# A change to a kernel

A Trainium2 kernel in raw Bass. Each change is traced through the code before it is run; then its result is given, and at the end why.

## The inputs

From the reference program:

~~~python
kernel_name = 'mk_adj_ffn_d1_adj_r2_523c96'
~~~

The reference program's inputs, by name, type and shape:

~~~text
x: float32 [4096, 512]
adj: float32 [4096, 4096]
L0_gnn_key: float32 [4096, 512]
L0_gnn_value: float32 [4096, 512]
L0_gnn_Wq: float32 [512, 512]
L0_gnn_bq: float32 [512]
L0_gnn_Wk: float32 [512, 512]
L0_gnn_bk: float32 [512]
L0_gnn_Wv: float32 [512, 512]
L0_gnn_bv: float32 [512]
L0_gnn_Wm: float32 [512, 512]
L0_gnn_bm: float32 [512]
L0_ffn_Wg: float32 [512, 8]
L0_ffn_bg: float32 [8]
L0_ffn_We: float32 [8, 512, 512]
L0_ffn_be: float32 [8, 512]
~~~

## The kernel

This version passes the check below. Parts that the changes do not touch are left out, as marked.

~~~python
from contextlib import ExitStack
import concourse.bass as bass
from concourse import mybir
F32 = mybir.dt.float32
F16 = mybir.dt.float16
U32 = mybir.dt.uint32
ALU = mybir.AluOpType
ACT = mybir.ActivationFunctionType
AX_X = mybir.AxisListType.X
P = 128
NEG = -1e9
THRESHOLD = 1e-5
EPS = 1e-5
WS = 16.0
def graph_attention_moe_kernel(nc, x, adj, keyT, valueT, Wq, bq, Wk, bk, Wv, bv, WmT, bm, Wg, bg, WeT, be, outs):
    N, D = x.shape
    E = WeT.shape[0]
    KC = D // P
    T = N // P
    GT = D // P
    G = T // GT
    GW = GT * P
    CW = 512
    C = N // CW
    MT = CW // P
    HALVES = len(outs)
    TH = T // HALVES
    NH = N // HALVES
    REGION = TH + 1
# ... lines 30 to 40 stand in the diff
    ADJ, PTR, SB, LAG = 4, 4, 4, 2
# ... lines 42 to 55 stand in the diff
            return ctx.enter_context(nc.sbuf_tensor(name, shape, dt))
        def sem(name):
            return ctx.enter_context(nc.semaphore(name))
        key_region = sb("key_region", [P, 2 * KC * N], F16)
        val_region = sb("val_region", [P, 2 * T * D], F16)
        work = sb("work", [P, WORK], F32)
# ... lines 62 to 65 left out
        raw = val_region[:, 0:8 * KC * D].bitcast(F32).rearrange("p (w k d) -> p w k d", w=4, k=KC)
        wq_raw, wk_raw, wv_raw, wmT_raw = (raw[:, i] for i in range(4))
        w_split = val_region[:, 8 * KC * D:16 * KC * D].rearrange("p (w h k d) -> p w h k d", w=4, h=2, k=KC)
        wq, wk, wv, wmT = (w_split[:, i] for i in range(4))
        taken = [0]
        def carve(words):
            at = taken[0]
            taken[0] += words
            assert taken[0] <= WORK, taken
            return work[:, at:at + words]
        foldA = carve(KC * D).bitcast(F16).rearrange("p (h k d) -> p h k d", h=2, k=KC)
        foldV = carve(KC * D).bitcast(F16).rearrange("p (h k d) -> p h k d", h=2, k=KC)
        key_in = carve(KC * GW).rearrange("p (k n) -> p k n", k=KC)
        val_in = carve(KC * GW).rearrange("p (k n) -> p k n", k=KC)
        x_in = carve(GT * D).rearrange("p (t d) -> p t d", t=GT)
        vT = carve(KC * GW).bitcast(F16).rearrange("p (h k n) -> p h k n", h=2, k=KC)
        xnT = carve(KC * GW).bitcast(F16).rearrange("p (h k n) -> p h k n", h=2, k=KC)
        r_junk = carve(D)
        q_out = carve(KC * GW).bitcast(F16).rearrange("p (t h k n) -> p t h k n", t=GT, h=2, k=KC)
        g_row = carve(D)
# ... lines 86 to 89 left out
        taken[0] = 0
        w = carve(N)
        p_split = carve(N).bitcast(F16).rearrange("p (c h n) -> p c (h n)", c=C, h=2)
        adj_in = carve(ADJ * CW).rearrange("p (c n) -> p c n", c=ADJ)
        pT = carve(PTR * MT * P).bitcast(F16).rearrange("p (b f n) -> p b f n", b=PTR, f=2 * MT)
# ... lines 95 to 110 stand in the diff
        k_real = q1_words[0:1, BLOCKS * E:BLOCKS * E + BLOCKS]
        is_spare = q1_words[0:1, BLOCKS * E + BLOCKS:BLOCKS * E + 2 * BLOCKS]
        later = q1_words[:, 0:P]
        passed = q1_words[:, P:P + 2 * E].rearrange("p (i e) -> p i e", i=2)
        assert BLOCKS * (E + 2) <= KC * P
        taken[0] = 0
        be_all = carve(E * D).rearrange("p (e d) -> p e d", e=E)
        tokT = carve(YB * KC * P).bitcast(F16).rearrange("p (b h k n) -> p b h k n", b=YB, h=2, k=KC)
        y_tmp = carve(2 * D).rearrange("p (b d) -> p b d", b=2)
        assert taken[0] <= 12288
# ... lines 121 to 130 stand in the diff
        c_row = sb("c_row", [P, D], F32)
        bq_col = sb("bq_col", [P, KC], F32)
        bk_col = sb("bk_col", [P, KC], F32)
        bv_col = sb("bv_col", [P, KC], F32)
        bq_split = sb("bq_split", [P, KC, 2], F16)
        bg_all = sb("bg_all", [P, E], F32)
        wg = sb("wg", [P, KC, E], F32)
        wg_split = sb("wg_split", [P, KC, 2 * E], F16)
# ... lines 139 to 166 left out
        picked = sb("picked", [P, E], F16)
        tri = sb("tri", [P, P], F32)
        tri_half = sb("tri_half", [P, P], F16)
        ones_half = sb("ones_half", [P, P], F16)
        row_ids = sb("row_ids", [P, TH], F32)
        pad_row = sb("pad_row", [P, ROW], F32)
        region_start = sb("region_start", [P, E], F32)
        next_slot = sb("next_slot", [P, E], F32)
        slots_after = [words[:, :].rearrange("p (t e) -> p t e", t=TH) for words in (tri, ones)]
# ... lines 176 to 185 left out
        iota_k = sb("iota_k", [1, BLOCKS], F32)
        block_no = sb("block_no", [P, 2], F32)
        tab_f = sb("tab_f", [1, 2, BLOCKS], F32)
        pad_at = sb("pad_at", [1, HALVES, E], U32)
        tab_row = sb("tab_row", [1, HALVES * BLOCKS], U32)
        tab_expert = sb("tab_expert", [1, HALVES * BLOCKS], U32)
        overlaps = sb("overlaps", [P, HALVES], U32)
# ... lines 193 to 195 left out
        tok_ids = sb("tok_ids", [P, TOKS], U32)
        tok_gates = sb("tok_gates", [P, TOKS], F32)
        tok_id = lambda b: tok_ids[:, b:b + 1]
        tok_gate = lambda b: tok_gates[:, b:b + 1]
        ps = ctx.enter_context(nc.psum_tensor("ps", [P, 8, 512], F32))
# ... lines 201 to 208 left out
        y_bank = lambda b: ps[:, b, :]
        tokT_bank = lambda b: ps[:, 5 + 2 * b, :]
        q_dram = nc.dram_tensor("q_scratch", (T, P, 2 * KC * P), F16, kind="Internal").ap()
        slots = [nc.dram_tensor(f"slots{h}", ((DUMMY + 1) * P, ROW), F32, kind="Internal").ap() for h in range(HALVES)]
        x_tiles = x.rearrange("(t p) d -> t p d", p=P)
        x_groups = x.rearrange("(t p) d -> p t d", p=P)
        keyT_v = keyT.rearrange("(k p) n -> p k n", p=P)
        valueT_v = valueT.rearrange("(k p) n -> p k n", p=P)
# ... lines 217 to 222 stand in the diff
        w_hi = sem("w_hi")
        w_lo = sem("w_lo")
        b_scaled = sem("b_scaled")
        b_hi = sem("b_hi")
# ... lines 227 to 257 left out
        proj_hi = sem("proj_hi")
        proj_lo = sem("proj_lo")
        q_stored = sem("q_stored")
        q_loaded = sem("q_loaded")
        q1_loaded = sem("q1_loaded")
        adj_loaded = [sem(f"adj_loaded{c}") for c in range(ADJ)]
# ... lines 264 to 308 left out
        slotted = sem("slotted")
        slotted_last = sem("slotted_last")
        tables_step = sem("tables_step")
# ... lines 312 to 317 stand in the diff
        tokT_mm = sem("tokT_mm")
        tokT_hi = sem("tokT_hi")
        tokT_lo = sem("tokT_lo")
        y_mm = sem("y_mm")
        y_biased = sem("y_biased")
# ... lines 323 to 339 stand in the diff
                return self.first >= back
            def beside(self, back):
                return self.has(back) and OF_HALF[self.first - back] == self.h
            def ahead(self):
                return Step(self.first + AHEAD)
        steps = [Step(s) for s in range(SEQ)]
        lead, rest = steps[:LEAD], steps[LEAD:]
        block = ctx.enter_context(nc.Block())
        @block.sync
        def _(sp):
# ... lines 350 to 359 left out
            def load_group(g):
                sp.dma_start(val_in, valueT_v[:, :, bass.ds(g * GW, GW)]).then_inc(val_loaded, 16)
                sp.dma_start(x_in, x_groups[:, bass.ds(g * GT, GT), :]).then_inc(x_loaded, 16)
                sp.dma_start(key_in, keyT_v[:, :, bass.ds(g * GW, GW)]).then_inc(key_loaded, 16)
            load_group(0)
            with sp.Fori(0, G - 1) as g:
                sp.wait_ge(val_lo, g + 1)
                sp.dma_start(val_in, valueT_v[:, :, bass.ds(g * GW + GW, GW)]).then_inc(val_loaded, 16)
                sp.wait_ge(xnT_mm, g * GT + GT)
                sp.wait_ge(r_done, g * GT + GT)
                sp.dma_start(x_in, x_groups[:, bass.ds(g * GT + GT, GT), :]).then_inc(x_loaded, 16)
                sp.wait_ge(key_lo, g + 1)
                sp.dma_start(key_in, keyT_v[:, :, bass.ds(g * GW + GW, GW)]).then_inc(key_loaded, 16)
                sp.wait_ge(proj_lo, g * 8 + 8)
                sp.dma_start(q_dram[bass.ds(g * GT, GT)].rearrange("t p f -> p t f"),
# ... lines 375 to 380 left out
            for c in range(ADJ):
                sp.dma_start(adj_in[:, c, :], adj_tiles[0, :, c * CW:(c + 1) * CW]).then_inc(adj_loaded[c], 16)
# ... lines 383 to 387 left out
            def settle():
                sp.sem_inc(wait_passed_sp, 1)
            def residual_io(t, h):
                sp.wait_ge(x1_done, t + 1)
                settle()
                sp.dma_start(x_res, x_tiles[t + 1]).then_inc(xres_loaded, 16)
                sp.dma_start(out_tiles[h][t - h * TH], x1_out).then_inc(x1_stored, 16)
            def adjacency(t, c):
                sp.wait_ge(s_read, t * C + c - ADJ + 1)
                settle()
                sp.dma_start(adj_in[:, c % ADJ, :], adj_tiles[t, :, c * CW:(c + 1) * CW]).then_inc(adj_loaded[c % ADJ], 16)
            def turn_probs(t, c):
                sp.wait_ge(p_lo, t * C + c + 1)
                settle()
                if not (is0(t) and c < PTR):
                    sp.wait_ge(pv_mm, t * C + c - PTR + 1)
                settle()
                sp.dma_start_transpose(pT[:, c % PTR, :, :], p_split[:, c, :]).then_inc(pT_loaded[c % PTR], 16)
            def turn_rows(t):
# ... lines 407 to 419 stand in the diff
                adjacency(t, 7)
                for c in range(ADJ, C):
                    turn_probs(t - 1, c)
                    if not last and c < C - 1:
# ... lines 424 to 434 stand in the diff
                    at = sp.value_load(pad_at[0:1, h, e:e + 1], min_val=0, max_val=(DUMMY - 1) * P)
                    sp.dma_start(slots[h][bass.ds(at, P), :], pad_row[:, :]).then_inc(padded[h], 16)
            for c in range(ADJ, C):
                adjacency(0, c)
            for c in range(ADJ):
                adjacency(1, c)
            attend_io(1)
            with sp.Fori(2, TH + 2) as t:
                attend_io(t, 0)
# ... lines 444 to 458 stand in the diff
                sp.dma_start(be_all[:, e, :], be[e:e + 1, :].to_broadcast([P, D])).then_inc(we_loaded[e], 16)
            sp.wait_ge(padded[0], 16 * E)
            for b in range(RING):
                sp.wait_ge(y_added[b], PRIMED)
            sp.wait_ge(slotted, 32 * TH)
            sp.wait_ge(s_read, T * C)
            sp.wait_ge(tables_done, 1)
            for c in range(5):
# ... lines 467 to 472 stand in the diff
            for c in range(5, C):
                turn_probs(T - 1, c)
                load_bias(c)
# ... lines 476 to 482 left out
            load_block(lead[3])
            expert_ready(0)
            sp.wait_ge(pv_mm, T * C)
            load_block(lead[4])
            load_block(lead[5])
            sp.wait_ge(x1_done, T)
            sp.dma_start(out_tiles[1][TH - 1], x1_out).then_inc(x1_stored, 16)
            for st in lead[6:9]:
                load_block(st)
# ... lines 492 to 494 left out
            for st in lead[9:13]:
                load_block(st)
            expert_ready(2)
            for st in lead[13:16]:
                load_block(st)
            expert_ready(3)
            for st in lead[16:19]:
                load_block(st)
            expert_ready(4)
# ... lines 504 to 515 stand in the diff
            sp.wait_ge(slotted_last, 32)
            sp.wait_ge(padded[1], 16 * E)
            for st in rest:
                load_block(st)
            for b in range(RING):
                sp.wait_ge(y_added[b], 16 * len(range(b, SEQ, RING)) + PRIMED)
        @block.gpsimd
        def _(pool):
# ... lines 524 to 537 left out
            for dst, step, n, base, per_row in ((pad_row[:, D:D + 1], 0, 1, NH, 1), (block_no[:, :], -2, 2, 0, 1), (row_ids[:, :], P, TH, 0, 1),
                                                (iota_k[:, :], 1, BLOCKS, 0, 0), (region_start[:, :], REGION * P, E, 0, 0)):
# ... lines 540 to 542 left out
            for h in range(HALVES):
                for q in range(4):
                    rows = P // 4
                    part = slice(q * rows, (q + 1) * rows)
                    nc.gpsimd.dma_start(outs[h][NH + q * rows:NH + (q + 1) * rows, :], pad_row[part, 0:D]
                                        ).then_inc(y_added[8 * h + 2 * q], 16)
                    nc.gpsimd.dma_start(slots[h][DUMMY * P + q * rows:DUMMY * P + (q + 1) * rows, :], pad_row[part, :]
                                        ).then_inc(y_added[8 * h + 2 * q + 1], 16)
            with pool.Fori(0, G) as g:
                pool.wait_ge(var_done, g + 1)
                nc.gpsimd.tensor_tensor(rstd[:, :], var_eps[:, :], neg_half[:, :], ALU.pow).then_inc(rstd_done, 1)
            def settle():
                pool.sem_inc(wait_passed_pool, 1)
            def inverse_deviation(t):
                pool.wait_ge(yvar_done, t + 1)
                settle()
                nc.gpsimd.tensor_tensor(rstd[:, 0:1], var_eps[:, 0:1], neg_half[:, 0:1], ALU.pow).then_inc(yrstd_done, 1)
            def scatter_row(t, h, i):
                done, before = (slotted_last, 0) if isl(t, T) else (slotted, t * 32)
                if i:
                    pool.wait_ge(done, before + 16)
# ... lines 564 to 570 stand in the diff
                settle()
                nc.gpsimd.indirect_dma_start(
                    out=slots[h], out_offset=bass.IndirectOffsetOnAxis(ap=where[:, i:i + 1], axis=0),
                    in_=row, in_offset=None).then_inc(done, 16)
# ... lines 575 to 577 left out
            with pool.Fori(0, TH) as t:
                inverse_deviation(t)
                scatter_rows(t, 0)
            with pool.Fori(TH, T - 2) as t:
# ... lines 582 to 585 left out
            def add_block(st):
                pool.wait_ge(y_scaled, st.count())
                settle()
                if any(st.beside(back) for back in range(1, BEHIND)):
                    k = st.at - st.h * BLOCKS
                    overlap = pool.value_load(overlaps[k:k + 1, st.h:st.h + 1], min_val=0, max_val=16)
                behind = next((back for back in range(BEHIND, 2 * BEHIND) if st.beside(back)), None)
                if behind:
                    pool.wait_ge(y_added[(st.first - behind) % RING], st.added(behind))
                    settle()
                for back in range(1, BEHIND):
                    if st.beside(back):
                        pool.wait_ge(y_added[(st.first - back) % RING], overlap + (st.added(back) - 16))
                        settle()
                nc.gpsimd.indirect_dma_start(
                    out=outs[st.h], out_offset=bass.IndirectOffsetOnAxis(ap=tok_id(st.b16), axis=0),
                    in_=y_out[:, st.b8, :], in_offset=None, compute_op=ALU.add).then_inc(y_added[st.b8], 16)
            for b in range(RING):
                pool.wait_ge(y_added[b], PRIMED)
                settle()
            pool.wait_ge(x1_stored, 16 * TH)
            pool.wait_ge(overlaps_done, 1)
            for st in lead:
# ... lines 609 to 614 left out
            pool.wait_ge(overlaps_done, 2)
# ... lines 616 to 618 left out
        def _(act):
# ... lines 620 to 664 left out
            def absolute(t, c):
# ... lines 666 to 668 left out
                nc.scalar.activation(w[:, c * CW:(c + 1) * CW], s_adj[:, c % 2, :], ACT.Abs).then_inc(abs_done, 1)
            def exponent(t, c):
# ... lines 671 to 677 left out
                if not is0(t):
                    act.wait_ge(pT_loaded[c % PTR], (t - 1) * 16 * (C // PTR) + 16 * (c // PTR + 1))
                nc.scalar.activation(p_split[:, c, 0:CW], w[:, c * CW:(c + 1) * CW], ACT.Exp,
# ... lines 681 to 684 left out
            def settle():
                act.sem_inc(wait_passed_act, 1)
            def load_piece(i, q):
                nc.scalar.dma_start(we_stage, weT_parts[i, :, q // 2, q % 2, :]).then_inc(piece_loaded, 16)
            def store_piece(i, q):
                act.wait_ge(piece_lo, i * PIECES + q + 1)
                settle()
                nc.scalar.dma_start(we_dram[i, :, q * 2 * WP:(q + 1) * 2 * WP],
                                    we_halves.rearrange("p h o -> p (h o)")).then_inc(piece_stored, 16)
            def piece_high(i, q):
                act.wait_ge(piece_loaded, i * (PIECES * 16) + (q + 1) * 16)
                if not (is0(i) and q == 0):
# ... lines 697 to 702 left out
            def attend(t, routes, splits=False, stores=False):
                last = isl(t, T)
                for c in range(4):
                    exponent(t - 1, c)
                if stores:
# ... lines 708 to 722 left out
                absolute(t, 3)
                if last:
                    load_expert(2)
                if splits:
# ... lines 727 to 733 stand in the diff
                absolute(t, 5)
                if splits:
                    store_piece(t - 2, 1)
# ... lines 737 to 741 left out
                    load_piece(t - 2, 3)
                if routes and not last:
                    gap_exponent(t - 2)
# ... lines 745 to 752 stand in the diff
            def gap_exponent(t):
                act.wait_ge(gate_step, t * GATE_STEPS + 6)
                nc.scalar.activation(egap[:, :], gap[:, :], ACT.Exp).then_inc(egap_done, 1)
            attend(1, False)
            attend(2, True, True)
            with act.Fori(3, TH + 2) as t:
                attend(t, True, True, True)
            attend(TH + 2, True, stores=True)
            with act.Fori(TH + 3, T - 1) as t:
# ... lines 762 to 765 left out
                exponent(T - 1, c)
                if c == 3:
                    gap_exponent(T - 3)
# ... lines 769 to 778 stand in the diff
                if st.has(RING):
                    act.wait_ge(y_added[st.b8], st.added(RING))
                nc.scalar.activation(y_out[:, st.b8, :], y_tmp[:, st.b2, :], ACT.Copy,
                                     scale=tok_gate(st.b16)).then_inc(y_scaled, 1)
            for b in range(PTR):
                act.wait_ge(pT_loaded[b], 16 * 2 * T)
            for st in lead[:AHEAD]:
                block_hi(st)
            for st in lead:
                block_hi(st.ahead())
                block_gate(st)
                if st.first == 0:
                    split_rows(T - 1)
# ... lines 792 to 797 left out
            for st in rest:
                if st.first + AHEAD < SEQ:
# ... lines 800 to 802 left out
        def _(dve):
            def settle():
                dve.sem_inc(wait_passed, 1)
            nc.vector.memset(ones[:, :], 1.0).then_inc(ones_ready, 1)
            dve.wait_ge(ones_ready, 1)
            def split_weights(pairs, first):
                for o in range(KC):
                    for i, (dst, src) in enumerate(pairs):
                        dve.wait_ge(w_hi, first + 2 * o + i + 1)
                        nc.vector.scalar_tensor_tensor(dst[:, 1, o, :], src[:, o, :], WS, dst[:, 0, o, :],
                                                       ALU.mult, ALU.subtract).then_inc(w_lo, 1)
# ... lines 814 to 830 left out
            nc.vector.tensor_tensor(bq_split[:, :, 1], bq_col[:, :], bq_split[:, :, 0], ALU.subtract).then_inc(bias_cols_wide, 1)
# ... lines 832 to 834 left out
            nc.vector.scalar_tensor_tensor(wg_split[:, :, E:2 * E], wg[:, :, :], WS, wg_split[:, :, 0:E],
                                           ALU.mult, ALU.subtract).then_inc(wg_lo, 1)
            def split_values(g):
                dve.wait_ge(val_hi, g + 1)
                nc.vector.tensor_tensor(vT[:, 1], val_in, vT[:, 0], ALU.subtract).then_inc(val_lo, 1)
            for i in range(2 * KC):
                dve.wait_ge(fold_hi, i + 1)
                f = foldA if i < KC else foldV
                nc.vector.scalar_tensor_tensor(f[:, 1, i % KC, :], ps[:, i, :], 1.0 / WS, f[:, 0, i % KC, :],
                                               ALU.mult, ALU.subtract).then_inc(fold_out, 1)
# ... lines 845 to 868 left out
            def normalize(g):
                dve.wait_ge(rstd_done, g + 1)
                for s in range(GT):
                    nc.vector.tensor_scalar(x_in[:, s, :], x_in[:, s, :], moments[:, s, 0:1], rstd[:, s:s + 1],
                                            ALU.subtract, ALU.mult).then_inc(xn_done, 1)
            def project(g, last=False):
                def turned(s):
                    dve.wait_ge(xnT_hi, g * GT + s + 1)
                    nc.vector.tensor_tensor(xnT[:, 1, :, s * P:(s + 1) * P],
                                            tr_bank(s).rearrange("p (k n) -> p k n", k=KC),
                                            xnT[:, 0, :, s * P:(s + 1) * P], ALU.subtract).then_inc(xnT_lo, 1)
# ... lines 880 to 887 left out
                for s in range(GT):
                    dve.wait_ge(proj_hi, g * 8 + s + 1)
                    nc.vector.tensor_tensor(v[:, 1, g * GT + s, :], mm_bank(s), v[:, 0, g * GT + s, :],
                                            ALU.subtract).then_inc(proj_lo, 1)
# ... lines 892 to 896 left out
                nc.vector.tensor_copy(r_all[:, bass.ds(g * GT, GT)], r_tmp[:, :]).then_inc(r_kept, 1)
                for j in range(KC):
                    dve.wait_ge(proj_hi, g * 8 + 4 + j + 1)
                    nc.vector.scalar_tensor_tensor(q_out[:, :, 1, j, :],
                                                   mm_bank(j).rearrange("p (t n) -> p t n", t=GT),
                                                   u_col[:, j:j + 1], q_out[:, :, 0, j, :],
                                                   ALU.add, ALU.subtract).then_inc(proj_lo, 1)
                    if j == 0 and not last:
                        split_values(g + 1)
                    if j == (0 if last else 1):
                        dve.wait_ge(key_hi, g + 1)
                        nc.vector.tensor_tensor(kT[:, g, 1], key_in,
                                                kT[:, g, 0], ALU.subtract).then_inc(key_lo, 1)
# ... lines 910 to 921 left out
            def row_consts(t):
                nc.vector.tensor_copy(r_cur[:, :], r_all[:, bass.ds(t, 1)]).then_inc(rcur_done, 1)
                dve.wait_ge(rcur_done, t + 1)
            def times_adj(t, c):
                dve.wait_ge(s_mm, t * C + c + 1)
                dve.wait_ge(adj_loaded[c % ADJ], t * 16 * (C // ADJ) + 16 * (c // ADJ + 1))
                nc.vector.scalar_tensor_tensor(s_adj[:, c % 2, :], s_bank(c), r_cur[:, :], adj_in[:, c % ADJ, :],
                                               ALU.add, ALU.mult).then_inc(s_read, 1)
            def mask(t, c):
                dve.wait_ge(abs_done, t * C + c + 1)
                masked = w[:, c * CW:(c + 1) * CW]
                nc.vector.tensor_scalar(masked, masked, THRESHOLD * SS, NEG * SS, ALU.is_lt, ALU.mult).then_inc(mask_done, 1)
                dve.wait_ge(mask_done, t * C + c + 1)
                settle()
# ... lines 936 to 943 left out
            def low_half(t, c):
                dve.wait_ge(p_hi, t * C + c + 1)
                nc.vector.tensor_tensor(p_split[:, c, CW:2 * CW], prob[:, c % 2, :], p_split[:, c, 0:CW],
                                        ALU.subtract).then_inc(p_lo, 1)
# ... lines 948 to 956 left out
            def residual(t):
# ... lines 958 to 960 left out
                if not is0(t):
                    dve.wait_ge(x1_stored, t * 16)
                nc.vector.scalar_tensor_tensor(x1_out, o_last if isl(t, T) else o_bank, inv_sum[:, :], x_res, ALU.mult,
# ... lines 964 to 970 left out
            def route_stats(t):
# ... lines 972 to 974 left out
                settle()
                nc.vector.bn_aggr(moments[:, 0, :], stats[:, 0, :]).then_inc(ymom_done, 1)
                dve.wait_ge(ymom_done, t + 1)
# ... lines 978 to 983 stand in the diff
                                        ALU.subtract, ALU.mult).then_inc(yn_done, 1)
# ... lines 985 to 991 stand in the diff
                n = [first]
                def step(ins):
                    n[0] += 1
# ... lines 995 to 997 left out
            def route_top2(t):
# ... lines 999 to 1002 left out
                settle()
                step(nc.vector.scalar_tensor_tensor(logits[:, :], gate_bank[:, E:2 * E], 1.0 / WS, logits_hi[:, :],
                                                    ALU.mult, ALU.add))
                settle()
                step(nc.vector.max(top8[:, :], logits[:, :]))
                settle()
                step(nc.vector.max_index(top_idx[:, :], top8[:, :], logits[:, :]))
                step(nc.vector.tensor_copy(top_idx_f[:, :], top_idx[:, :]))
                step(nc.vector.tensor_tensor(gap[:, :], top8[:, 1:2], top8[:, 0:1], ALU.subtract))
            def route_gates(t):
                gates = gate_last if isl(t, T) else gate
                step = stepper(gate_step, t, GATE_STEPS, 6)
                dve.wait_ge(egap_done, t + 1)
                if isl(t, T - 1):
                    dve.wait_ge(slotted, t * 32)
# ... lines 1018 to 1024 left out
            def route_slots(t, h):
# ... lines 1026 to 1033 left out
                nc.vector.tensor_copy(slots_after[h][:, bass.ds(t - h * TH, 1), :],
                                      next_slot[:, :].rearrange("p (a e) -> p a e", a=1))
                step(nc.vector.tensor_copy((slots_last if isl(t, T) else slots_u)[:, :], slots_f[:, :]))
# ... lines 1037 to 1049 left out
            def sum_blocks(h):
# ... lines 1051 to 1054 left out
                if h:
                    dve.wait_ge(slotted, 32 * (T - 1))
# ... lines 1057 to 1084 left out
            def span_blocks(h):
# ... lines 1086 to 1105 left out
                nc.vector.tensor_scalar(overlaps[:, h:h + 1], span, 16.0, None, ALU.mult
                                        ).then_inc(overlaps_done, 1)
# ... lines 1108 to 1110 left out
            def piece_low(i, q):
                dve.wait_ge(piece_hi, i * PIECES + q + 1)
                nc.vector.scalar_tensor_tensor(we_halves[:, 1, :], we_stage, WS, we_halves[:, 0, :],
                                               ALU.mult, ALU.subtract).then_inc(piece_lo, 1)
# ... lines 1115 to 1180 left out
            with dve.Fori(2, TH + 2) as t:
                attend(t, 0)
            attend(TH + 2, 1, counts=True)
            attend(TH + 3, 1, spreads=True)
            with dve.Fori(TH + 4, T - 1) as t:
# ... lines 1186 to 1196 left out
            low_half(T - 1, 5)
            route_rows(T - 2)
            low_half(T - 1, 6)
            route_low(T - 2, 1)
# ... lines 1201 to 1214 stand in the diff
                if st.has(2):
                    dve.wait_ge(y_scaled, st.count(2))
                nc.vector.scalar_tensor_tensor(y_tmp[:, st.b2, :], y_bank(st.bank), 1.0 / WS, be_all[:, e, :],
                                               ALU.mult, ALU.add).then_inc(y_biased, 1)
            for st in lead[:AHEAD]:
# ... lines 1220 to 1223 left out
            for st in lead:
# ... lines 1225 to 1252 left out
            for st in rest:
                if st.first + AHEAD < SEQ:
# ... lines 1255 to 1257 left out
        def _(pe):
            def product(bank, pairs):
                n = len(pairs)
                for k, (st, mv) in enumerate(pairs):
                    nc.tensor.matmul(bank, st[0], mv[0], start=(k == 0), stop=False)
                    nc.tensor.matmul(bank, st[0], mv[1], start=False, stop=False)
                    last = nc.tensor.matmul(bank, st[1], mv[0], start=False, stop=(k == n - 1))
                return last
# ... lines 1266 to 1270 left out
            def fold(first, left, right):
                for o in range(KC):
                    pe.wait_ge(w_lo, 2 * first + 2 * o + 2)
                    for i in range(KC):
                        bank, col = ps[:, first + i, :], slice(i * P, (i + 1) * P)
# ... lines 1276 to 1334 left out
            def scores(t, c):
# ... lines 1336 to 1342 left out
                elif c == 0:
                    pe.wait_ge(q_loaded, 16 if is0(t) else t * 16)
# ... lines 1345 to 1349 left out
            def times_values(t, c):
# ... lines 1351 to 1355 left out
                bank = o_last if isl(t, T) else o_bank
# ... lines 1357 to 1376 left out
            def attend(t, routes):
                scores(t, 0)
                scores(t, 1)
                for c in range(C):
                    if c >= LAG:
                        times_values(t - 1, c - LAG)
                    elif routes:
# ... lines 1384 to 1396 left out
            with pe.Fori(2, T - 1) as t:
                attend(t, True)
            def attend_last():
# ... lines 1400 to 1410 left out
                for c in range(2, C):
                    times_values(t - 1, c)
                    if c == 3:
                        gate_logits(t - 2)
                    if c == 6:
# ... lines 1416 to 1435 stand in the diff
                if c == 6:
                    for st in lead[:AHEAD]:
                        turn_block(st)
            pe.wait_ge(tables_done, 1)
            for st in lead:
                turn_block(st.ahead())
# ... lines 1442 to 1453 left out
            for st in rest:
                if st.first + AHEAD < SEQ:
                    turn_block(st.ahead())
                multiply_block(st)
def kernel(x, adj, L0_gnn_key, L0_gnn_value, L0_gnn_Wq, L0_gnn_bq, L0_gnn_Wk, L0_gnn_bk, L0_gnn_Wv, L0_gnn_bv,
# ... lines 1459 to 1472 left out
    for name, a in laid_out.items():
        a = np.ascontiguousarray(a)
        arrays[f"in_{name}"] = a
        args.append(nc.dram_tensor(f"in_{name}", a.shape, mybir.dt.from_np(a.dtype), kind="ExternalInput").ap())
    halves, rows = 2, x.shape[0] // 2
    results = [nc.dram_tensor(f"out_{h}", (rows + P, x.shape[1]), mybir.dt.float32, kind="ExternalOutput").ap()
# ... lines 1479 to 1481 left out
    return np.concatenate([r.results[0][f"out_{h}"][:rows] for h in range(halves)], axis=0)
~~~

## The check

Each version is built for the chip and then run in the instruction-level simulator with its race detector on. The run must end, and the outputs must be finite and agree with the reference within bounds. A version can fail by a data race, a semaphore race, a deadlock, NaN or inf, wrong values, a read of memory that it has not written, or a refusal by the build. The simulator fills memory that was never written with NaN and refuses most reads of bytes that still belong to an earlier tile.

## Change 1, to the kernel above

~~~diff
--- before.py
+++ after.py
@@ -30,11 +30,13 @@
     DUMMY = E * REGION
     BLOCKS = (2 * NH + E * (P - 1)) // P
     SEQ = HALVES * BLOCKS
-    LEAD, PAIRS = 29, 10
+    LEAD, PAIRS = 33, 6
+    AT_ONCE = 3
     OF_HALF = [0] * LEAD + [1] * LEAD + [0, 1] * PAIRS
     AHEAD = 2
     TOKS = 16
     ROW = D + 2
+    ROW_AT = D + 8
     RING = 16
     YB = 4
     BEHIND = 3
@@ -42,14 +44,15 @@
     GATE_STEPS, PICK_STEPS, SLOT_STEPS = 9, 2, 5
     TURNS_AFTER = ((), (0, 1), (2, 3), ())
     TABLE_STEPS = 25
-    assert TOKS % RING == 0 and len(OF_HALF) == SEQ and LEAD + PAIRS == BLOCKS and (T % HALVES) == 0
+    TURNED = AT_ONCE * (T - 1 - (TH + 4))
+    assert TURNED <= BLOCKS and TOKS % RING == 0 and len(OF_HALF) == SEQ and LEAD + PAIRS == BLOCKS and (T % HALVES) == 0
     PIECES = 4
     WP = D // 2
     assert E * 2 == TH and E == C and CW == D
     PRIMED = 16
     SS = WS * float(N) ** 0.5
     assert D == 512 and GW == 512 and SS == 1024.0
-    WORK = 17924
+    WORK = 17930
     ctx = ExitStack()
     with ctx:
         def sb(name, shape, dt):
@@ -95,16 +98,19 @@
         s_adj = carve(2 * CW).rearrange("p (b n) -> p b n", b=2)
         prob = carve(2 * CW).rearrange("p (b n) -> p b n", b=2)
         q_in = carve(KC * P).bitcast(F16).rearrange("p (h k n) -> p h k n", h=2, k=KC)
-        row_split = carve(D).bitcast(F16)
-        row_hi_part, row_lo_part = row_split[:, 0:D], row_split[:, D:2 * D]
         ynT = carve(KC * P).bitcast(F16).rearrange("p (f n) -> p f n", f=2 * KC)
         x_res = carve(D)
         x1_out = carve(D)
-        row_buf = carve(ROW)
         q1_words = carve(KC * P)
         q_in1 = q1_words.bitcast(F16).rearrange("p (h k n) -> p h k n", h=2, k=KC)
         carve(ROW - KC * P)
         row_before = work[:, taken[0] - ROW:taken[0]]
+        row_buf = carve(ROW)
+        carve(-taken[0] % 8)
+        row_pack = carve(ROW)
+        row_split = row_pack[:, 0:D].bitcast(F16)
+        row_hi_part, row_lo_part = row_split[:, 0:D], row_split[:, D:2 * D]
+        stage = q1_words.bitcast(F16).rearrange("p (f n) -> p f n", f=2 * KC)
         we_stage = q1_words[:, 0:WP]
         we_halves = q1_words[:, WP:2 * WP].bitcast(F16).rearrange("p (h o) -> p h o", h=2)
         behind = q1_words[0:1, 0:BLOCKS * E].rearrange("p (b e) -> p b e", b=BLOCKS)
@@ -121,10 +127,10 @@
         moe_words = val_region[:, :].bitcast(F32)
         y_out = moe_words[:, 0:RING * D].rearrange("p (b d) -> p b d", b=RING)
         adj_at = 2 * N
-        tok_in = [work[:, at:at + ROW] for at in (adj_at, adj_at + ROW, adj_at + 2 * ROW, 12288)]
-        tok_in += [moe_words[:, at:at + ROW] for at in range(RING * D, RING * D + (TOKS - YB) * ROW, ROW)]
-        row_last = moe_words[:, RING * D + (TOKS - YB) * ROW:RING * D + (TOKS - YB + 1) * ROW]
-        assert len(tok_in) == TOKS and adj_at + 3 * ROW <= adj_at + ADJ * CW <= 12288
+        tok_in = [work[:, at:at + ROW] for at in (adj_at, adj_at + ROW_AT, adj_at + 2 * ROW_AT, 12288)]
+        tok_in += [moe_words[:, at:at + ROW] for at in range(RING * D, RING * D + (TOKS - YB) * ROW_AT, ROW_AT)]
+        row_last = moe_words[:, RING * D + (TOKS - YB) * ROW_AT:RING * D + (TOKS - YB) * ROW_AT + ROW]
+        assert len(tok_in) == TOKS and adj_at + 3 * ROW_AT <= adj_at + ADJ * CW <= 12288
         ident = sb("ident", [P, P], F32)
         ones = sb("ones", [P, P], F32)
         neg_half = sb("neg_half", [P, GT], F32)
@@ -217,6 +223,7 @@
         adj_tiles = adj.rearrange("(t p) n -> t p n", p=P)
         out_tiles = [o.rearrange("(t p) d -> t p d", p=P) for o in outs]
         weT_parts = WeT.rearrange("e (a k p) (c o) -> (e a) p k c o", a=2, p=P, c=2)
+        tok_dram = nc.dram_tensor("turned_rows", (TURNED, P, 2 * KC * P), F16, kind="Internal").ap()
         we_dram = nc.dram_tensor("we_halves", (2 * E, P, PIECES * 2 * WP), F16, kind="Internal").ap()
         wqk_loaded = [sem(f"wqk_loaded{o}") for o in range(KC)]
         wvm_loaded = [sem(f"wvm_loaded{o}") for o in range(KC)]
@@ -312,6 +319,8 @@
         slots_reset = sem("slots_reset")
         tables_done = sem("tables_done")
         overlaps_done = sem("overlaps_done")
+        rows_turned = sem("rows_turned")
+        rows_kept = sem("rows_kept")
         padded = [sem(f"padded{h}") for h in range(HALVES)]
         tok_loaded = [sem(f"tok_loaded{b}") for b in range(TOKS)]
         tok_meta = sem("tok_meta")
@@ -323,17 +332,24 @@
         y_scaled = sem("y_scaled")
         y_added = [sem(f"y_added{b}") for b in range(RING)]
         row_at = lambda t: (row_last if isl(t, T) else row_before if isl(t, T - 1) else row_buf)
+        turned_row = lambda st: tok_in[st.b16][:, 0:D].bitcast(F16).rearrange("p (f n) -> p f n", f=2 * KC)
         is0 = lambda g: isinstance(g, int) and g == 0
         isl = lambda g, n: isinstance(g, int) and g == n - 1
         class Step:
             def __init__(self, first):
                 self.first, self.h = first, OF_HALF[first]
                 self.at = OF_HALF[:first].count(self.h) + self.h * BLOCKS
+                self.i1 = OF_HALF[:first].count(1)
+                self.t2, self.t4 = self.i1 % 2, self.i1 % YB
                 self.b2, self.bank, self.b8, self.b16 = first % 2, first % YB, first % RING, first % TOKS
             def count(self, back=0):
                 return self.first - back + 1
             def uses(self, n, back=0):
                 return (self.first - back) // n + 1
+            def loads(self):
+                return sum(16 * (2 - OF_HALF[s]) for s in range(self.b16, self.first + 1, TOKS))
+            def step_of_row(self, back):
+                return [s for s in range(SEQ) if OF_HALF[s] == 1][self.i1 - back]
             def added(self, back):
                 return self.uses(RING, back) * 16 + PRIMED
             def has(self, back):
@@ -407,13 +423,32 @@
                 sp.wait_ge(row_lo, t + 1)
                 settle()
                 sp.dma_start_transpose(ynT, row_split).then_inc(ynT_loaded, 16)
-            def attend_io(t, h=None, last=False):
+            def turn_block(t, i):
+                b = (t - (TH + 4)) * AT_ONCE + i
+                sp.wait_ge(overlaps_done, 1)
+                sp.wait_ge(padded[0], 16 * E)
+                sp.wait_ge(slotted, 32 * TH)
+                if not is0(b):
+                    sp.wait_ge(rows_kept, b * 16)
+                settle()
+                at = sp.value_load(tab_row[0:1, bass.ds(b, 1)], min_val=0, max_val=DUMMY * P)
+                sp.dma_start_transpose(stage, slots[0].bitcast(F16)[bass.ds(at, P), 0:2 * D]).then_inc(rows_turned, 16)
+            def keep_block(t, i):
+                b = (t - (TH + 4)) * AT_ONCE + i
+                sp.wait_ge(rows_turned, b * 16 + 16)
+                settle()
+                sp.dma_start(tok_dram[b], stage.rearrange("p f n -> p (f n)")).then_inc(rows_kept, 16)
+            def attend_io(t, h=None, last=False, turns=False):
                 turn_probs(t - 1, 0)
                 turn_probs(t - 1, 1)
+                if turns:
+                    turn_block(t, 0)
                 adjacency(t, 4)
                 adjacency(t, 5)
                 turn_probs(t - 1, 2)
                 adjacency(t, 6)
+                if turns:
+                    keep_block(t, 0)
                 turn_probs(t - 1, 3)
                 if h is not None:
                     residual_io(t - 2, h)
@@ -424,11 +459,17 @@
                         adjacency(t + 1, c - ADJ)
                     if c == 4 and h is not None:
                         turn_rows(t - 2)
+                    if turns and c in (4, 7):
+                        turn_block(t, 1 + c // 7)
+                    if turns and c == 6:
+                        keep_block(t, 1)
                 if not last:
                     sp.wait_ge(s_mm, t * C + C)
                     settle()
                     sp.dma_start(q_in, q_dram[t + 1]).then_inc(q_loaded, 16)
                     adjacency(t + 1, C - 1 - ADJ)
+                if turns:
+                    keep_block(t, 2)
             def pad_regions(h):
                 sp.wait_ge(tables_done, h + 1)
                 for e in range(E):
@@ -444,15 +485,31 @@
             attend_io(TH + 2, 1)
             attend_io(TH + 3, 1)
             pad_regions(0)
-            with sp.Fori(TH + 4, T - 1) as t:
-                attend_io(t, 1)
+            attend_io(TH + 4, 1, turns=True)
+            with sp.Fori(TH + 5, T - 1) as t:
+                attend_io(t, 1, turns=True)
             attend_io(T - 1, 1, last=True)
             def load_block(st):
                 if st.has(TOKS):
-                    sp.wait_ge(tokT_mm, st.count(TOKS))
-                    sp.wait_ge(tok_meta, st.count(TOKS))
-                at = sp.value_load(tab_row[0:1, bass.ds(st.at, 1)], min_val=0, max_val=DUMMY * P)
-                sp.dma_start(tok_in[st.b16], slots[st.h][bass.ds(at, P), :]).then_inc(tok_loaded[st.b16], 16)
+                    user = steps[st.first - TOKS]
+                    if user.h:
+                        sp.wait_ge(tokT_mm, user.i1 + 1)
+                    else:
+                        sp.wait_ge(y_mm, user.count())
+                    sp.wait_ge(tok_meta, user.count())
+                row = tok_in[st.b16]
+                if st.h or st.at >= TURNED:
+                    at = sp.value_load(tab_row[0:1, bass.ds(st.at, 1)], min_val=0, max_val=DUMMY * P)
+                if st.h:
+                    sp.dma_start(row, slots[1][bass.ds(at, P), :]).then_inc(tok_loaded[st.b16], 16)
+                elif st.at >= TURNED:
+                    sp.dma_start_transpose(turned_row(st), slots[0].bitcast(F16)[bass.ds(at, P), 0:2 * D]
+                                           ).then_inc(tok_loaded[st.b16], 16)
+                    sp.dma_start(row[:, D:ROW], slots[0][bass.ds(at, P), D:ROW]).then_inc(tok_loaded[st.b16], 16)
+                else:
+                    at = sp.value_load(tab_row[0:1, bass.ds(st.at, 1)], min_val=0, max_val=DUMMY * P)
+                    sp.dma_start(row[:, 0:D].bitcast(F16), tok_dram[st.at]).then_inc(tok_loaded[st.b16], 16)
+                    sp.dma_start(row[:, D:ROW], slots[0][bass.ds(at, P), D:ROW]).then_inc(tok_loaded[st.b16], 16)
             def load_bias(e):
                 sp.wait_ge(exp_done, (T - 1) * C + e + 1)
                 sp.wait_ge(p_hi, (T - 1) * C + e + 1)
@@ -467,6 +524,8 @@
                 turn_probs(T - 1, c)
                 load_bias(c)
                 if 0 < c < 4:
+                    if c == 1:
+                        sp.wait_ge(rows_kept, 16 * TURNED)
                     load_block(lead[c - 1])
                 if c == 3:
                     residual_io(T - 2, 1)
@@ -504,12 +563,11 @@
             for st in lead[19:21]:
                 load_block(st)
             expert_ready(5)
-            for st in lead[21:23]:
-                load_block(st)
+            load_block(lead[21])
             expert_ready(6)
-            load_block(lead[23])
+            load_block(lead[22])
             expert_ready(7)
-            for st in lead[24:]:
+            for st in lead[23:]:
                 load_block(st)
             pad_regions(1)
             sp.wait_ge(slotted, 32 * (T - 1))
@@ -564,7 +622,7 @@
                 else:
                     pool.wait_ge(slot_step, t * SLOT_STEPS + SLOT_STEPS)
                 settle()
-                row = row_at(t)
+                row = row_at(t) if h else row_pack
                 gates, where = (gate_last, slots_last) if isl(t, T) else (gate, slots_u)
                 nc.gpsimd.tensor_copy(row[:, D + 1:D + 2], gates[:, i:i + 1]).then_inc(gate_put, 1)
                 pool.wait_ge(gate_put, t * 2 + i + 1)
@@ -727,7 +785,7 @@
                     store_piece(t - 2, 0)
                     load_piece(t - 2, 1)
                 if routes:
-                    split_rows(t - 2)
+                    split_rows(t - 2, stores)
                 absolute(t, 4)
                 if splits:
                     piece_high(t - 2, 1)
@@ -745,8 +803,10 @@
                 absolute(t, 7)
                 if splits:
                     piece_high(t - 2, 3)
-            def split_rows(t):
+            def split_rows(t, packed=False):
                 act.wait_ge(yn_done, t + 1)
+                if packed:
+                    act.wait_ge(slotted, t * 32)
                 if not is0(t):
                     act.wait_ge(ynT_loaded, t * 16)
                 nc.scalar.activation(row_hi_part, row_at(t)[:, 0:D], ACT.Copy).then_inc(row_hi, 1)
@@ -769,10 +829,12 @@
             act.wait_ge(p_hi, T * C)
             split_rows(T - 2)
             def block_hi(st):
-                act.wait_ge(tokT_mm, st.count())
-                if st.has(YB):
-                    act.wait_ge(y_mm, st.count(YB))
-                nc.scalar.activation(tokT[:, st.bank, 0], tokT_bank(st.b2).rearrange("p (k n) -> p k n", k=KC),
+                if not st.h:
+                    return
+                act.wait_ge(tokT_mm, st.i1 + 1)
+                if st.i1 >= YB:
+                    act.wait_ge(y_mm, st.step_of_row(YB) + 1)
+                nc.scalar.activation(tokT[:, st.t4, 0], tokT_bank(st.t2).rearrange("p (k n) -> p k n", k=KC),
                                      ACT.Copy).then_inc(tokT_hi, 1)
             def block_gate(st):
                 act.wait_ge(y_biased, st.count())
@@ -978,6 +1040,8 @@
                 nc.vector.tensor_scalar(var_eps[:, 0:1], moments[:, 0, 1:2], EPS, None, ALU.add).then_inc(yvar_done, 1)
             def route_rows(t):
                 dve.wait_ge(yrstd_done, t + 1)
+                if isl(t, T - 1):
+                    dve.wait_ge(rows_kept, 16 * TURNED)
                 if not is0(t) and not isl(t, T) and not isl(t, T - 1):
                     dve.wait_ge(slotted, t * 32)
                 nc.vector.tensor_scalar(row_at(t)[:, 0:D], x1_out, moments[:, 0, 0:1], rstd[:, 0:1],
@@ -985,7 +1049,7 @@
             def route_low(t, h):
                 dve.wait_ge(row_hi, t + 1)
                 row = row_at(t)
-                nc.vector.tensor_copy(row[:, D:D + 1], row_ids[:, bass.ds(t - h * TH, 1)])
+                nc.vector.tensor_copy((row if h else row_pack)[:, D:D + 1], row_ids[:, bass.ds(t - h * TH, 1)])
                 nc.vector.tensor_tensor(row_lo_part, row[:, 0:D], row_hi_part,
                                         ALU.subtract).then_inc(row_lo, 1)
             def stepper(done, t, per_tile, first=0):
@@ -1201,14 +1265,16 @@
             low_half(T - 1, 7)
             inverse_sum(T - 1)
             def block_lo(st):
-                dve.wait_ge(tok_loaded[st.b16], st.uses(TOKS) * 16)
+                dve.wait_ge(tok_loaded[st.b16], st.loads())
                 if st.has(TOKS):
                     dve.wait_ge(y_added[st.b8], st.added(TOKS))
                 nc.vector.tensor_copy(tok_id(st.b16), tok_in[st.b16][:, D:D + 1])
                 nc.vector.tensor_copy(tok_gate(st.b16), tok_in[st.b16][:, D + 1:D + 2]).then_inc(tok_meta, 1)
-                dve.wait_ge(tokT_hi, st.count())
-                nc.vector.tensor_tensor(tokT[:, st.bank, 1], tokT_bank(st.b2).rearrange("p (k n) -> p k n", k=KC),
-                                        tokT[:, st.bank, 0], ALU.subtract).then_inc(tokT_lo, 1)
+                if not st.h:
+                    return
+                dve.wait_ge(tokT_hi, st.i1 + 1)
+                nc.vector.tensor_tensor(tokT[:, st.t4, 1], tokT_bank(st.t2).rearrange("p (k n) -> p k n", k=KC),
+                                        tokT[:, st.t4, 0], ALU.subtract).then_inc(tokT_lo, 1)
             def block_bias(st):
                 e = dve.value_load(tab_expert[0:1, bass.ds(st.at, 1)], min_val=0, max_val=E - 1)
                 dve.wait_ge(y_mm, st.count())
@@ -1416,20 +1482,27 @@
                         ranks(t - 2)
             attend_last()
             def turn_block(st):
-                pe.wait_ge(tok_loaded[st.b16], st.uses(TOKS) * 16)
-                if st.has(2):
-                    pe.wait_ge(tokT_lo, st.count(2))
+                if not st.h:
+                    return
+                pe.wait_ge(tok_loaded[st.b16], st.loads())
+                if st.i1 >= 2:
+                    pe.wait_ge(tokT_lo, st.i1 - 1)
                 for k in range(KC):
-                    last = nc.tensor.transpose(tokT_bank(st.b2)[:, k * P:(k + 1) * P],
+                    last = nc.tensor.transpose(tokT_bank(st.t2)[:, k * P:(k + 1) * P],
                                                tok_in[st.b16][:, k * P:(k + 1) * P], ident[:, :])
                 last.then_inc(tokT_mm, 1)
             def multiply_block(st):
                 e = pe.value_load(tab_expert[0:1, bass.ds(st.at, 1)], min_val=0, max_val=E - 1)
                 pe.wait_ge(we_ready, e + 1)
-                pe.wait_ge(tokT_lo, st.count())
+                if st.h:
+                    pe.wait_ge(tokT_lo, st.i1 + 1)
+                    rows = tokT[:, st.t4]
+                else:
+                    pe.wait_ge(tok_loaded[st.b16], st.loads())
+                    rows = turned_row(st).rearrange("p (h k) n -> p h k n", h=2)
                 if st.has(YB):
                     pe.wait_ge(y_biased, st.count(YB))
-                product(y_bank(st.bank), [((tokT[:, st.bank, 0, k, :], tokT[:, st.bank, 1, k, :]),
+                product(y_bank(st.bank), [((rows[:, 0, k, :], rows[:, 1, k, :]),
                                          (we[:, e, k, 0], we[:, e, k, 1])) for k in range(KC)]).then_inc(y_mm, 1)
             for c in range(C):
                 times_values(T - 1, c)
~~~

### Trace

1. The hunks, in the diff's order.
   - Constants: LEAD 33, PAIRS 6, AT_ONCE 3, ROW_AT, TURNED, WORK 17930.
   - Carving: `row_split` moves into the new `row_pack`; `stage` is laid on `q1_words`.
   - `tok_in` and `row_last` get pitch ROW_AT.
   - New DRAM `tok_dram`; new semaphores `rows_turned`, `rows_kept`.
   - `Step` gains `i1`, `t2`, `t4`, `loads`, `step_of_row`.
   - SP: new `turn_block`/`keep_block` in `attend_io`, a new `load_block`, a `rows_kept` wait, reordered `expert_ready`.
   - Pool scatters first-half rows from `row_pack`. ACT `split_rows(packed)` and `block_hi` change.
   - DVE `route_rows`, `route_low`, `block_lo` change. PE `turn_block`, `multiply_block` change.

2. Sizes. SS = 1024 gives N = 4096, so T = 32, TH = 16, E = C = 8, KC = 4. BLOCKS = (4096+1016)//128 = 39 and 33+6 = 39. TURNED = 3·(31−20) = 33 ≤ 39. SEQ = 78 = 33+33+12. The asserts hold.

3. Space in `work`: w 4096, p_split to 8192, adj_in to 10240, pT to 12288, s_adj 13312, prob 14336, q_in 14848, ynT 15360, x_res 15872, x1_out 16384, q1_words 16896, two more to 16898, row_buf to 17412, pad 4 to 17416, row_pack to 17930. This equals WORK exactly. `row_before` is 16384..16898. In `val_region`, 16384 words, row_last ends at 8192+12·520+514 = 14946. tok_in[2] ends at 9746, inside adj_in.

4. Transpose destinations need 32-byte alignment (the Trainium skill, DMA: Bandwidth & Descriptors). `stage` is at word 16384; ROW_AT is 520 words = 2080 bytes = 65·32; row_pack starts at byte 69664 = 2177·32. The offsets are multiples of 32. Data are 2-byte, 128 partitions, destination SBUF, issuer SP. All printed transposes are issued from SP, so no second transposing stream arises. The skill does not say whether a register row offset or the 2056-byte DRAM pitch is restricted.

5. Is `row_pack` complete before a scatter? ACT writes high halves; DVE waits `row_hi`, writes word D and the low halves; the gate logits come from the transposed row, so `slot_step` follows. Pool writes D+1, waits `gate_put`, and scatters all 514 words. Every word has a writer.

6. Is `row_pack` overwritten while a scatter reads it? With `stores` set, t = 3..18 gives rows 1..16, each waiting `slotted` ≥ 32·row. Row 1 waits 32, row 8 waits 256, row 16 waits 512, which is every first-half scatter. DVE's low write follows `row_hi`, hence that wait. Later rows scatter from `row_buf`. A cycle is not added: `yn_done` already follows the same `slotted` wait in `route_rows`.

7. `stage` for tiles 20..30. For t = 20 int, b = 0, 1, 2; b = 0 skips the `rows_kept` wait, b = 1 waits 16. For t = 25, b = 15..17 wait 240..272. For t = 30, b = 30..32; the last store brings `rows_kept` to 528. Each transpose follows the previous store, and each store waits `rows_turned` ≥ 16(b+1). Every increment is separated from the next, so neither wait can be met by another.

8. Who else owns `q1_words`? Weight pieces, the first-half tables, then `row_before`. `overlaps_done` ≥ 1 stands before `stage`; the full table code is left out. `route_rows(T-2)` waits `rows_kept` ≥ 528 before writing `row_before`. Second-half tables wait `slotted` 32·31, after that row's scatter. The aliases are ordered in both directions.

9. Could `turn_block` read the dummy rows before their priming DMA? It does not wait `y_added`. Spare blocks point at DUMMY·P. The first half has 4096 assignments, and eight rounded-up counts give at least 33 blocks unless every count is a multiple of 128. Indices 0..32 are then real. Real rows are covered by `padded[0]` and `slotted` 512. Only exact multiples would bring in a dummy row.

10. Could SP block in tile 20? `turn_block(20,0)` waits for the table made in DVE tile 19. Adjacency for tile 19 is wholly issued and pieces 0..3 of tile 20 too, so DVE reaches it. No cycle appears.

11. Loads. `loads()` for first 0 is 32, for 16 is 64, for 32 is 96. Both DMAs of an h = 0 load must land before the total is met. Step 33 (slot 1) gives 32+32+16 = 80. Reuse: step 16 waits `y_mm` ≥ 1 and `tok_meta` ≥ 1; step 49 waits `tokT_mm` ≥ 1. PE therefore no longer reads the slot, and DVE has copied id and gate.

12. Does waiting on `y_mm` deadlock against `expert_ready`? Block k has expert at most k when no expert is empty. Steps 16..18 need blocks 0..2 with experts 0..3 ready; 19, 20 need 3, 4 with 4 ready; 21 needs 5 with 5; 22 needs 6 with 6; 23 needs 7 with all. The altered order matches each count.

13. Second-half rows. Step 33 has i1 = 0, bank 5; i1 = 2 waits `tokT_lo` ≥ 1, the earlier user of that bank. `tokT` slot i1 = 4 waits `y_mm` of row 0, step 33, that is 34. The pairs, steps 66..77, keep i1 = 33..38 on odd steps, and `step_of_row` finds the right step across the gap.

14. Numbers. A stored row is high halves then low halves, so the eight transposed blocks regroup as (h k). PE contracts the same unscaled parts as `tokT` did. Padding zeros remain zero in fp16.

15. The old `tokT_lo` wait also held PE behind DVE. What now protects banks 0..3 and `y_tmp`? `lead[0]` is loaded after `s_read` ≥ T·C, and `expert_ready(0)` stands after `residual_io(T-2)`, which waits `x1_done`. PE itself passes `times_values(T-1)` first, so the probabilities' transposes are over before `block_bias` writes. The map of the attention banks is left out, so gate and rank banks cannot be placed.

16. Weighing: no printed line shows a failure. The riskiest new access is scattering from `row_pack` while ACT refills it, closed by `act.wait_ge(slotted, t * 32)`; next is PE reading `tok_in` directly, closed by the `y_mm` wait in `load_block`. Residual risk lies in the DRAM transpose at a register offset and in the unseen banks. The forecast is a pass.

Verdict before the run: it passes the check (chance of passing: 69 in 100).

### Result

The version failed with a data race.

~~~text
RaceCondition: Single-core race (core 0)
WRITE(work) without proper synchronization with prior op WRITE(work) that updates q1_loaded to 16, but this WRITE only waited on q1_loaded >= 0. The prior op is SDMA packets on HWDGE queue of SP (qSPDynamicHW) engines 0,1,2,3,4,5,6,7,8,9,10,11,12,13,14,15 (#53 on engine 0).
Prior Instruction I-118 :  SP DMACopy wait:S[q_stored]>=112 out=[dt.float16@work_set+32768:[[35860, 128], [1, 1024]]] in=[dt.float16@q_scratch_set+131072:[[1024, 128], [1, 1024]]] queue=qSPDynamicHW mode=Copy oob_is_err=True cce_op=AluOpType.bypass single_packet=False ant_dge_precooked=True  update:S[q1_loaded]+=16
Current Instruction I-4799 : ACT Activation wait:S[q_stored]>=112 out=[dt.float16@work_set+29696:[[35860, 128], [1024, 4], [1, 128]]] in=[dt.float32@ps_set+2048:[[4096, 128], [1, 512]], dt.float32@uc_set:[[5, 128], [1, 1]], 1, 0] func=ActivationFunctionType.Identity  update:S[proj_hi]++1
~~~

## Trying a fix

The message pairs the SP load of `q_in1` with an ACT write that raises `proj_hi`; both are printed with the wait `q_stored` >= 112, seven group stores. The load fills fp16 elements 32768..33791, words 16384..16895. The ACT output starts at 29696, word 14848, which is `q_out`; its fourth block, 29696 + 3·1024, covers 32768..32895. So the last group's projection still writes where the early load lands. The change moved `row_split` and `row_buf` from in front of `q1_words = carve(KC * P)`, sliding it from word 17410 to 16384; the projection carves reach at least 17408 through `g_row`. A repair by carving order puts `q1_words` beyond them and keeps `stage` and `row_pack` 32-byte aligned. A later load would give up the prefetch; carving order suffices. No other printed alias needs moving.

~~~diff
--- before.py
+++ after.py
@@ -102,11 +102,11 @@
         x_res = carve(D)
         x1_out = carve(D)
+        row_pack = carve(ROW)
+        row_buf = carve(ROW)
+        carve(-taken[0] % 8)
         q1_words = carve(KC * P)
         q_in1 = q1_words.bitcast(F16).rearrange("p (h k n) -> p h k n", h=2, k=KC)
         carve(ROW - KC * P)
         row_before = work[:, taken[0] - ROW:taken[0]]
-        row_buf = carve(ROW)
-        carve(-taken[0] % 8)
-        row_pack = carve(ROW)
         row_split = row_pack[:, 0:D].bitcast(F16)
         row_hi_part, row_lo_part = row_split[:, 0:D], row_split[:, D:2 * D]
~~~

`row_pack` takes 16384..16898, `row_buf` 16898..17412, four pad words follow, and `q1_words` starts at 17416, a multiple of eight. With two more words the total is 17930, exactly WORK, and `row_before` keeps its shape. `row_pack` now covers part of `q_out` and two words of `g_row`, but it is first written after row 0's residual, likely behind all projection stores. The remaining risk is a fault in the DRAM transposes or the new expert waits that the early race hid. Chance of passing: 77 in 100.

The patched version passed the check.

The run confirms that moving `q1_words` to word 17416 closes the race; the patched version was not run on a chip. It cures the overlap by placement, adds no wait and keeps the change whole, with `WORK` still 17930. Holding the q tile 1 load until the last group's store has completed would order the two writes as well (not run). That `row_pack` is first written behind all projection stores was a guess at left-out lines; the run reported no race there.

## Why change 1 failed

The deciding rule comes from the message: a write must be ordered after an earlier write to the same bytes. Before the change placement stood in for a wait, with `q1_words` at 17410..17922.

A chip would be exposed too: the Trainium skill says engines are synchronised only through semaphores, so either write may land last and spoil q tile 1 or the last group's fourth tile (not run).

The trace in hindsight. Step 8 went wrong. It asks "Who else owns `q1_words`?", lists only weight pieces, tables and `row_before`, and ends "The aliases are ordered in both directions." It left out owners in the first carving and the q tile 1 load through `q_in1`.

Step 3 had the needed number, 16384..16896, but summed only the second carving. Summing the first from `foldA` puts `q_out` at 14848..16896, and the diff shows that `q1_words` used to follow `row_buf`. The load's own wait is not in the printed code, yet the new overlap was visible, and `q_in1` with `q1_loaded` pointed to a load that lands there.

Step 16 is therefore false where it says "no printed line shows a failure". It ranked `row_pack` as the riskiest access, although no line closed the overlap of the moved `q1_words` with `q_out`. Step 6 is false in a detail that does not touch its point: of the later rows, by `row_at`, row 30 scatters from `row_before` and row 31 from `row_last`, not from `row_buf`. The patched version even puts `row_pack` on the words of `q_out` that `q1_words` had taken, and it passes. The sums in steps 2, 3, 7 and 11 recount correctly.

To carry over. When a change moves or resizes a view in a buffer that is carved more than once, recompute the view's word range against every carving, and check that its first write is ordered after the last use of the same words by each overlapping owner from the earlier phase.
